# A change to a kernel

A Trainium2 kernel in raw Bass. Each change is traced through the code before it is run; then its result is given, and at the end why.

## The inputs

The reference program's inputs, by name, type and shape:

~~~text
L0_attn_input_seq_embs: float32 [1, 2048, 256]
L0_attn_Wq: float32 [256, 256]
L0_attn_Wk: float32 [256, 256]
L0_attn_Wv: float32 [256, 256]
L0_ffn_w_ln1: float32 [256]
L0_ffn_wq: float32 [256, 256]
L0_ffn_bq: float32 [256]
L0_ffn_wk: float32 [256, 256]
L0_ffn_bk: float32 [256]
L0_ffn_wv: float32 [256, 256]
L0_ffn_bv: float32 [256]
L0_ffn_wo: float32 [256, 256]
L0_ffn_w_ln2: float32 [256]
L0_ffn_w_router: float32 [256, 8]
L0_ffn_w_gate_e: float32 [8, 256, 176]
L0_ffn_w_up_e: float32 [8, 256, 176]
L0_ffn_w_down_e: float32 [8, 176, 256]
L0_ffn_w_sh_gate: float32 [256, 704]
L0_ffn_w_sh_up: float32 [256, 704]
L0_ffn_w_sh_down: float32 [704, 256]
L0_ffn_w_sh_eg: float32 [256, 1]
~~~

## The kernel

This version passes the check below. Parts that the changes do not touch are left out, as marked.

~~~python
from contextlib import ExitStack
import concourse.bass as bass
from concourse import mybir
P = 128
T, D = 2048, 256
H, HD = 16, 16
NT = T // P
CH = 512
NCH = T // CH
KC = D // P
G = 4
NG = H // G
NEXP, MOE_I, SH_I = 8, 176, 704
I_ALL = NEXP * MOE_I + SH_I
NIC = -(-I_ALL // P)
NR = NEXP + 1
LN_EPS, RMS_EPS = 1e-5, 1e-6
THETA = 1000000.0
NEG = -1e30
VC = HD + 1
KROWS = 3 * HD
F32 = mybir.dt.float32
F32R = mybir.dt.float32r
BF16 = mybir.dt.bfloat16
ALU = mybir.AluOpType
ACT = mybir.ActivationFunctionType
AX = mybir.AxisListType
C_ID, C_MMAX, C_MST, C_MA = 0, 128, 256, 384
C_COS = C_MA + H * H
C_SIN = C_COS + NT * 16
C_KEY = C_SIN + NT * 32
C_ALL = C_KEY + NEXP
def score_pieces():
    out = []
    for g in range(NG):
        for c in range(NCH):
            for r in range(CH // P):
                keys = P * (CH // P * c + r + 1)
                for b in range(-(-keys // CH)):
                    w = min(CH, keys - b * CH)
                    diagonal = (b + 1) * CH >= keys
                    for pairs in ([[0, 1]] if 2 * w <= CH else [[0], [1]]):
                        for e in range(2):
                            out.append((g, c, r, pairs, e, b * CH, w, diagonal))
    return out
PIECES = score_pieces()
STEPS = [(g, c, kb) for g in range(NG) for c in range(NCH) for kb in range(CH // P * (c + 1))]
NS = len(STEPS)
NU = NG * NCH
UNIT_FIRST = [STEPS.index((g, c, 0)) for g in range(NG) for c in range(NCH)]
UNIT_LAST = [s - 1 for s in UNIT_FIRST[1:]] + [NS - 1]
PIECE_END = [max(i for i, p in enumerate(PIECES) if p[:2] == (g, c)) + 1 for g in range(NG) for c in range(NCH)]
def pieces_by_step():
    def at(s):
        line = [(0, PIECE_END[1]), (8, PIECE_END[2]), (20, PIECE_END[3])]
        line += [(20 + 40 * g, PIECE_END[4 * g + 3]) for g in range(1, NG)] + [(NS + 1, len(PIECES))]
        for (a, x), (b, y) in zip(line, line[1:]):
            if s <= b:
                return x + -(-(y - x) * (s - a) // (b - a))
    return [at(s) for s in range(NS + 1)]
GIVEN = pieces_by_step()
MAX_STEP = [next((s for s in range(NS) if GIVEN[s + 1] >= e), NS) if GIVEN[0] < e else -1 for e in PIECE_END]
def block_program(nc, x, wproj, bqkv, wln, wo, wr, wmoe, consts, sel, out, sq, sa, sx, sn, sc):
    xv = x.rearrange("(t p) d -> p t d", p=P)
    outv = out.rearrange("(t p) d -> p t d", p=P)
    with ExitStack() as ctx:
        def sb(name, shape, dt, stack=ctx):
            return stack.enter_context(nc.sbuf_tensor(name, shape, dt))
        def ps(name, shape, dt=F32, stack=ctx):
            return stack.enter_context(nc.psum_tensor(name, shape, dt))
        def sem(name):
            return ctx.enter_context(nc.semaphore(name))
# ... lines 73 to 91 left out
        qkp = [sb(f"qkp{b}", [P, 4, 4 * (b + 1), HD], F32, s12) for b in range(4)]
        avp = [sb(f"avp{b}", [P, 4, 4 * (b + 1), HD], F32, s12) for b in range(4)]
        alog = sb("alog", [P, H, H], F32, s12)
# ... lines 95 to 190 left out
        py = [ps(f"py{i}", [P, CH], F32, p3) for i in range(2)]
# ... lines 192 to 233 left out
        nm_step = sem("nm_step")
        nm_ready = sem("nm_ready")
        nt_ready = sem("nt_ready")
        bn = sem("bn")
        nr_ready = sem("nr_ready")
        nr_out = [sem(f"nr_out{i}") for i in range(2)]
        nr_in = [sem(f"nr_in{i}") for i in range(2)]
        st_ready = sem("st_ready")
        exped = sem("exped")
        av_done = sem("av_done")
        o_zero = sem("o_zero")
        o_read = sem("o_read")
        ot_ready = sem("ot_ready")
# ... lines 247 to 249 left out
        a_in = [sem(f"a_in{i}") for i in range(2)]
        a_prod = sem("a_prod")
        a_log = sem("a_log")
        a_masked = sem("a_masked")
# ... lines 254 to 256 left out
        a_sum = sem("a_sum")
# ... lines 258 to 298 left out
        fin = sem("fin")
        def tiles(eng, step):
            for m in range(2):
                step(m, 0)
                step(m, 1)
            with eng.Fori(2, NT // 2 - 1) as m:
                step(m, 0)
                step(m, 1)
            step(NT // 2 - 1, 0)
            step(NT // 2 - 1, 1)
        def at_least(tile, n):
            return not isinstance(tile, int) or tile >= n
        def at_most(tile, n):
            return not isinstance(tile, int) or tile <= n
        misc_uses = {}
        for u in range(NU):
            misc_uses.setdefault(MAX_STEP[u] + 1 if MAX_STEP[u] >= 0 else -1, []).append(("neg", u))
        for u in range(NU):
            misc_uses.setdefault(UNIT_LAST[u] + 1, []).append(("ctx", u))
        misc_order = [use for s in range(-1, NS + 2) for use in misc_uses.get(s, [])]
        a_steps = {}
        for t in range(NT):
            base = t * (NS // NT)
            a_steps.setdefault(base + 2, []).append(("reduce", t))
            a_steps.setdefault(base + 4, []).append(("max", t))
            a_steps.setdefault(base + 6, []).append(("exp", t))
            a_steps.setdefault(base + 8, []).append(("sum", t))
        OUTPUT = {1: "y_copy", 2: "out_a", 3: "out_b"}
        PREPARE = {4: "turn_ctx0", 5: "turn_ctx1", 6: "proj_a", 7: "proj_b", 9: "normalise", 10: "turn_h0",
                   11: "turn_h1", 12: "logits", 13: "turn_logits", 14: "softmax", 15: "top2", 16: "turn_comb"}
        PREP_ORDER = [PREPARE[k] for k in sorted(PREPARE)]
        BANKED = ("turn_ctx0", "turn_ctx1", "proj_a", "proj_b", "turn_h0", "turn_h1", "logits", "turn_logits",
                  "turn_comb", "out_a", "out_b")
        def side_plan():
            plan = [(-1, w, 0) for w in PREP_ORDER]
            for c in range(NCH + 1):
                for ic in range(NIC):
                    if c >= 1 and ic in OUTPUT:
                        plan.append((c * NIC + ic, OUTPUT[ic], c - 1))
                    if c + 1 < NCH and ic in PREPARE:
                        plan.append((c * NIC + ic, PREPARE[ic], c + 1))
            return plan
        SIDE = side_plan()
        side_use = {(w, c): n for n, (w, c) in enumerate((w, c) for _, w, c in SIDE if w in BANKED)}
        M3 = NCH * NIC
        MS_AFTER = 3
        def run_side(step, do):
            for at, w, c in SIDE:
                if at == step:
                    do(w, c)
        block = ctx.enter_context(nc.Block())
        @block.sync
        def _(sp):
# ... lines 352 to 359 left out
            def qk_out(m, par):
                sp.wait_ge(q_lo, 2 * m + par + 1)
                for piece, src in ((0, sth), (1, stl)):
                    sp.dma_start(sq[piece].rearrange("(c p) n -> p c n", p=P)[:, :, bass.ds((2 * m + par) * P, P)],
                                 src[:, par, :, :].bitcast(F32)).then_inc(sq_out[par], 16)
            def step(m, par):
                t = 2 * m + par
                if at_least(t, 1):
                    if par:
                        qk_out(m, 0)
                    else:
                        qk_out(m - 1, 1)
                sp.wait_ge(e_a, t + 1)
                sp.dma_start(sa[bass.ds(t, 1), :, :].rearrange("a p n -> p (a n)"), asb[:, par, :]).then_inc(sa_out[par], 16)
# ... lines 374 to 380 left out
            def load_stack(g):
                for dst, base, order in ((qs, 0, (0, 0, 1)), (ks, D, (0, 1, 0))):
                    for b, piece in enumerate(order):
                        src = sq[piece][base + 64 * g:base + 64 * g + 64, :].rearrange("(s e d) n -> e d s n", s=2, e=2)
                        for e in range(2):
                            rows = slice(KROWS * e + HD * b, KROWS * e + HD * b + HD)
                            into = qs[g % 2][rows, :, e, :] if dst is qs else ks[g % 2][rows, :, :]
                            sp.dma_start(into.bitcast(F32), src[e]).then_inc(stk_in[g % 2], 16)
# ... lines 389 to 392 left out
            def load_a(t):
                if t >= 2:
                    sp.wait_ge(a_done, t - 1)
                sp.dma_start(ain[:, t % 2, :], sa[t]).then_inc(a_in[t % 2], 16)
            sp.wait_ge(sx_out, 16)
            sp.wait_ge(v_done, NT)
            sp.wait_ge(mm_ka, NT)
            load_a(0)
            load_a(1)
            next_a = 2
            for s in range(-1, NS + 3):
                for kind, u in misc_uses.get(s - 1, []) if s > -1 else []:
                    g, c = divmod(u, NCH)
                    if kind == "neg":
                        sp.wait_ge(nr_ready, u + 1)
                        sp.dma_start(sn[u], nmr[:, u % 2, :]).then_inc(nr_out[u % 2], 16)
                        sp.wait_ge(nr_out[u % 2], 16 * (u // 2 + 1))
                        for e in range(2):
                            sp.dma_start(qs[g % 2][2 * KROWS:2 * KROWS + 2, :, e, c * CH:(c + 1) * CH].bitcast(F32),
                                         sn[u, 4 * e:4 * e + 4, :].rearrange("(a b) n -> a b n", a=2)).then_inc(nr_in[u % 2], 16)
                for u in range(NU):
                    if s == UNIT_LAST[u] + 3:
                        g, c = divmod(u, NCH)
                        sp.wait_ge(ctx_ready, u + 1)
                        sp.dma_start(sc[:, 4 * c:4 * c + 4, 64 * g:64 * g + 64], ctxs[:, u % 2, :, :]).then_inc(ctx_out[u % 2], 16)
                        if c == NCH - 1 and g + 2 < NG:
                            sp.wait_ge(av_done, UNIT_LAST[u] + 1)
                            load_stack(g + 2)
                if next_a < NT and s == (next_a - 1) * (NS // NT):
                    load_a(next_a)
                    next_a += 1
            sp.wait_ge(att_end, 4)
            for i in range(2):
                sp.wait_ge(ctx_out[i], 16 * NU // 2)
                sp.wait_ge(nr_in[i], 32 * NU // 2)
            sp.dma_start(woraw[:, :, :], wo.rearrange("(k p) n -> p k n", p=P)).then_inc(ws_in, 16)
            sp.dma_start(wrraw[:, :, :], wr.rearrange("(k p) n -> p k n", p=P)).then_inc(ws_in, 16)
            def load_chunk(c):
                if c >= 1:
                    sp.wait_ge(sd_read, side_use["turn_h1", c - 1] + 1)
                sp.dma_start(ctxin[:, :, :], sc[:, 4 * c:4 * c + 4, :]).then_inc(cx_in, 16)
                sp.dma_start(xin[:, :, :], sx[:, 4 * c:4 * c + 4, :]).then_inc(xr_in, 16)
# ... lines 435 to 441 left out
            for c in range(1, NCH + 1):
                if 2 <= c < NCH:
                    load_chunk(c)
                for n in range(2):
                    sp.wait_ge(out_ready, 2 * (c - 1) + n + 1)
                    t2 = slice(4 * (c - 1) + 2 * n, 4 * (c - 1) + 2 * n + 2)
                    sp.dma_start(outv[:, t2, :], res[:, t2, :]).then_inc(fin, 16)
            sp.wait_ge(fin, 16 * 2 * NCH)
        @block.gpsimd
        def _(pool):
# ... lines 452 to 459 left out
            for c in range(NCH):
                t4 = slice(4 * c, 4 * c + 4)
                pool.wait_ge(stats, c + 1)
                pool.tensor_scalar(tmpr[:, t4], mv[:, t4, 1], LN_EPS, None, ALU.add).then_inc(rs_step, 1)
                pool.wait_ge(rs_step, 4 * c + 1)
                pool.tensor_tensor(rstd[:, t4], tmpr[:, t4], half[:, :], ALU.pow).then_inc(rs_ln, 4)
# ... lines 466 to 469 left out
                pool.wait_ge(rs_step, 4 * c + 3)
                pool.tensor_scalar(tmpr[:, t4], tmpr[:, t4], RMS_EPS, None, ALU.add).then_inc(rs_step, 1)
                pool.wait_ge(rs_step, 4 * c + 4)
                pool.tensor_tensor(rms1[:, t4], tmpr[:, t4], half[:, :], ALU.pow).then_inc(rs_rms, 4)
            pool.wait_ge(b_in, 32)
            pool.wait_ge(c_in, 16)
            def step(m, par):
                t = 2 * m + par
                pool.wait_ge(e_qk, t + 1)
                pool.tensor_tensor(qksb[:, par, :], qksb[:, par, :], bias[:, 0:2 * D], ALU.add).then_inc(biased, 1)
                pool.wait_ge(e_v, t + 1)
                pool.tensor_tensor(v[:, bass.ds(t, 1), :, 0:HD].rearrange("p a h d -> p (a h) d"),
                                   vst[:, par, :].rearrange("p (h d) -> p h d", h=H),
                                   bias[:, 2 * D:3 * D].rearrange("p (h d) -> p h d", h=H), ALU.add).then_inc(v_done, 1)
                pool.wait_ge(biased, t + 1)
                if at_least(t, 2):
# ... lines 486 to 505 left out
            def products(t, m, par):
                pool.wait_ge(a_in[par], 16 * (m + 1))
                if at_least(t, 1):
                    pool.wait_ge(a_log, t)
                for b in range(4):
                    n = 4 * (b + 1)
                    q = ain[:, par, 4 * b * HD:4 * (b + 1) * HD].rearrange("p (h d) -> p h d", d=HD)
                    k = ain[:, par, D:D + n * HD].rearrange("p (g d) -> p g d", d=HD)
                    last = pool.tensor_tensor(qkp[b][:, :, :, :], q.unsqueeze(2).broadcast_to([P, 4, n, HD]),
                                              k.unsqueeze(1).broadcast_to([P, 4, n, HD]), ALU.mult)
                last.then_inc(a_prod, 1)
            TREE_ALL = 4 + 13 + 1
            def token_tile(m, par, last_tile=False):
                t = 2 * m + par
                pool.wait_ge(a_log, t + 1)
                pool.tensor_tensor(amask[:, :, :], alog[:, :, :], mask_a, ALU.add).then_inc(a_masked, 1)
                if not last_tile:
                    products(t + 1, m + par, 1 - par)
# ... lines 524 to 537 left out
                while left:
                    for b in sorted(left):
# ... lines 540 to 545 left out
                        else:
                            dst, lo, hi = (avp[b][:, :, 0:n // 2, :].rearrange("p h g d -> p h (g d)"),
                                           avp[b][:, :, 0:n // 2, :].rearrange("p h g d -> p h (g d)"),
                                           avp[b][:, :, n // 2:n, :].rearrange("p h g d -> p h (g d)"))
                        pool.tensor_tensor(dst, lo, hi, ALU.add).then_inc(a_tree, 1)
                        issued += 1
                        pending[b] = issued
# ... lines 553 to 562 left out
                rt = res[:, bass.ds(t, 1), :].rearrange("p a d -> p (a d)")
                pool.tensor_tensor(rt, rt, ascl[:, :, :].rearrange("p h d -> p (h d)"), ALU.add).then_inc(a_done, 1)
            products(0, 0, 0)
            token_tile(0, 0)
# ... lines 567 to 584 left out
            def mean_squares(c):
                pool.wait_ge(sq_done, c + 1)
                pool.tensor_scalar(msq1[:, :], msq[:, :], 1.0 / D, RMS_EPS, ALU.mult, ALU.add).then_inc(ms_step, 1)
                pool.wait_ge(ms_step, c + 1)
                pool.tensor_tensor(rms2[:, :], msq1[:, :], half3[:, :], ALU.pow).then_inc(r2_ready, 1)
                rt4 = res[:, 4 * c:4 * c + 4, :]
                pool.tensor_tensor(rt4, rt4, x1[:, :, :], ALU.add).then_inc(res_x1, 1)
            for ic in range(NIC):
                pool.wait_ge(m_hi, ic + 1)
# ... lines 594 to 600 left out
        def _(act):
# ... lines 602 to 605 left out
            def hi_of_x(t, par):
                act.wait_ge(tp_ready, t + 1)
                if at_least(t, 2):
                    act.wait_ge(mm_ka, t - 1)
                act.activation(xh[:, par, :, :], tp[:, 0:KC * P].rearrange("p (k n) -> p k n", k=KC), ACT.Copy).then_inc(x_hi, 1)
            def hi_of_q(m, par):
                t = 2 * m + par
                act.wait_ge(qt_ready, t + 1)
                if at_least(m, 1):
                    act.wait_ge(sq_out[par], 32 * m)
                act.activation(sth[:, par, :, :], qt[:, :, :], ACT.Copy).then_inc(q_hi, 1)
            hi_of_x(0, 0)
            act.wait_ge(rs_rms, 4)
            def step(m, par):
                t = 2 * m + par
                if at_most(t, NT - 2):
# ... lines 622 to 637 left out
                if at_least(t, 1):
                    if par:
                        hi_of_q(m, 0)
                    else:
                        hi_of_q(m - 1, 1)
            tiles(act, step)
            hi_of_q(NT // 2 - 1, 1)
            act.wait_ge(q_lo, NT)
            act.wait_ge(v_done, NT)
            act.wait_ge(sx_out, 16)
            for i in range(2):
                act.wait_ge(sa_out[i], 16 * (NT // 2))
                act.wait_ge(sq_out[i], 32 * (NT // 2))
            def exp_pair(s, pr):
                g, c, kb = STEPS[s]
                off = max(0, kb * P - c * CH)
                act.wait_ge(st_ready, 2 * s + pr + 1)
                if s >= 2:
                    act.wait_ge(av_done, s - 1)
                act.activation(pt[:, s % 2, pr, :, off:CH], st[pr][:, :, off:CH], ACT.Exp).then_inc(exped, 1)
            def neg_rows(u):
                act.wait_ge(nt_ready, u + 1)
                if u >= 2:
                    act.wait_ge(nr_out[u % 2], 16 * (u // 2))
                act.activation(nmr[:, u % 2, :], misc[0:8, :], ACT.Copy).then_inc(nr_ready, 1)
            for s in range(-1, NS + 3):
                if 0 <= s < NS:
                    exp_pair(s, 0)
                if s - 1 in UNIT_LAST:
# ... lines 667 to 670 left out
                    act.activation(osb[:, :], o[:, :], ACT.Copy).then_inc(o_read, 1)
                if 0 <= s < NS:
                    exp_pair(s, 1)
                for kind, u in misc_uses.get(s, []):
                    if kind == "neg":
                        neg_rows(u)
                for kind, t in a_steps.get(s, []):
                    if kind == "exp":
                        act.wait_ge(a_shift, t + 1)
                        if t >= 1:
                            act.wait_ge(a_tree, 18 * (t - 1) + 4)
                        act.activation(aexp[:, :, :], ashift[:, :, :], ACT.Exp).then_inc(a_exp, 1)
            act.wait_ge(o_read, NU)
            act.sem_inc(att_end, 1)
            act.wait_ge(att_end, 4)
# ... lines 686 to 688 left out
            def split_weights(ic):
                act.wait_ge(m_in[ic % 2], 16 * (ic // 2 + 1))
                act.activation(mh[ic][:, :, :], mraw[:, ic % 2, :, :], ACT.Copy).then_inc(m_hi, 1)
            def side_act(w, c):
# ... lines 693 to 711 left out
                elif w == "y_copy":
                    act.wait_ge(y_used, NIC * (c + 1))
                    act.wait_ge(res_x1, min(c + 2, NCH))
                    act.wait_ge(hn_ready, min(c + 2, NCH))
                    for f in range(2):
                        last = act.activation(x1[:, 2 * f:2 * f + 2, :].rearrange("p a n -> p (a n)"), py[f][:, :], ACT.Copy)
# ... lines 718 to 740 left out
        def _(dve):
# ... lines 742 to 766 left out
            def normalise(t, par):
                dve.wait_ge(rs_ln, t + 1)
                if at_least(t, 2):
                    dve.wait_ge(tp_ready, t - 1)
                for dst in (xnp[:, par, :], xn[:, bass.ds(t, 1), :].rearrange("p a d -> p (a d)")):
                    last = dve.tensor_scalar(dst, res[:, bass.ds(t, 1), :].rearrange("p a d -> p (a d)"),
                                             mv[:, bass.ds(t, 1), 0], rstd[:, bass.ds(t, 1)], ALU.subtract, ALU.mult)
                last.then_inc(xn_done, 1)
            def lo_of_x(t, par):
                dve.wait_ge(x_hi, t + 1)
                if at_least(t, 2):
                    dve.wait_ge(mm_ka, t - 1)
                dve.tensor_tensor(xl[:, par, :, :], tp[:, 0:KC * P].rearrange("p (k n) -> p k n", k=KC),
                                  xh[:, par, :, :].bitcast(F32), ALU.subtract).then_inc(x_lo, 1)
            def lo_of_q(m, par):
                t = 2 * m + par
                dve.wait_ge(q_hi, t + 1)
                dve.tensor_tensor(stl[:, par, :, :], qt[:, :, :], sth[:, par, :, :].bitcast(F32), ALU.subtract).then_inc(q_lo, 1)
            normalise(0, 0)
            normalise(1, 1)
            lo_of_x(0, 0)
            def step(m, par):
                t = 2 * m + par
                if at_most(t, NT - 3):
# ... lines 791 to 802 left out
                if at_least(t, 2):
                    dve.wait_ge(qt_ready, t - 1)
                dve.tensor_tensor(qkr[:, par, :], rt1[:, par, :], rt2[:, par, :], ALU.add).then_inc(roped, 1)
                if at_least(t, 1):
                    if par:
                        lo_of_q(m, 0)
                    else:
                        lo_of_q(m - 1, 1)
            tiles(dve, step)
            lo_of_q(NT // 2 - 1, 1)
            dve.wait_ge(mm_ka, NT)
            dve.wait_ge(v_done, NT)
            dve.wait_ge(sx_out, 16)
            for i in range(2):
                dve.wait_ge(sa_out[i], 16 * (NT // 2))
                dve.wait_ge(sq_out[i], 32 * (NT // 2))
            dve.memset(alog[:, :, :], 0.0).then_inc(a_sum, 1)
            def take_max(i):
                g, c, r, pairs, e, k0, w, _ = PIECES[i]
                dve.wait_ge(mx_ready, i + 1)
                u = g * NCH + c
                if u >= 2:
                    dve.wait_ge(nm_step, 2 * (u - 2) + 1)
                dve.tensor_reduce(mxp[:, u % 2, r, pairs[0]:pairs[-1] + 1, e, k0 // CH],
                                  mx[i % 2][:, 0:w * len(pairs)].rearrange("p (s k) -> p s k", k=w),
                                  AX.X, ALU.max).then_inc(mx_read, 1)
            def negate(u):
                g, c = divmod(u, NCH)
                dve.wait_ge(mx_read, PIECE_END[u])
                if u >= 1:
                    dve.wait_ge(nm_ready, u)
                dve.tensor_reduce(nmx[:, :, :, :], mxp[:, u % 2, :, :, :, 0:c + 1], AX.X, ALU.max, negate=True).then_inc(nm_step, 1)
                dve.wait_ge(nm_step, 2 * u + 1)
                if u >= 2:
                    dve.wait_ge(nt_ready, u - 1)
                dst = nmt[:, u % 2, :, :].rearrange("p r (e a s) -> p r e a s", e=2, a=2)
                src = nmx[:, :, :, :].rearrange("p r s e -> p r e s")
                dve.tensor_copy(dst[:, :, :, 0, :], src).then_inc(nm_step, 1)
                dve.wait_ge(nm_step, 2 * u + 2)
                dve.tensor_tensor(dst[:, :, :, 1, :], src, dst[:, :, :, 0, :].bitcast(F32), ALU.subtract).then_inc(nm_ready, 1)
            def context(u):
                dve.wait_ge(ot_ready, u + 1)
                if u >= 1:
                    dve.wait_ge(ctx_ready, u)
                ov = misc[:, :].rearrange("p (r j d) -> p r j d", r=CH // P, j=G)
                dve.reciprocal(orec[:, :, :], ov[:, :, :, HD]).then_inc(o_rec, 1)
                dve.wait_ge(o_rec, u + 1)
                if u >= 2:
                    dve.wait_ge(ctx_out[u % 2], 16 * (u // 2))
                dve.tensor_tensor(ctxs[:, u % 2, :, :].rearrange("p r (j d) -> p r j d", j=G), ov[:, :, :, 0:HD],
                                  orec[:, :, :].unsqueeze(3).broadcast_to([P, CH // P, G, HD]),
                                  ALU.mult).then_inc(ctx_ready, 1)
            def over_heads(kind, t):
                if kind == "reduce":
                    dve.wait_ge(a_prod, t + 1)
                    if t >= 1:
                        dve.wait_ge(a_masked, t)
                    else:
                        dve.wait_ge(a_sum, 1)
                    for b in range(4):
                        last = dve.tensor_reduce(alog[:, 4 * b:4 * b + 4, 0:4 * (b + 1)], qkp[b][:, :, :, :], AX.X, ALU.add)
                    last.then_inc(a_log, 1)
                elif kind == "max":
                    dve.wait_ge(a_masked, t + 1)
                    dve.tensor_reduce(amx[:, :], amask[:, :, :], AX.X, ALU.max).then_inc(a_max, 1)
                elif kind == "sum":
                    dve.wait_ge(a_exp, t + 1)
                    if t >= 1:
                        dve.wait_ge(a_rec, t)
                    dve.tensor_reduce(asum[:, :], aexp[:, :, :], AX.X, ALU.add).then_inc(a_sum, 1)
                    dve.wait_ge(a_sum, t + 2)
                    if t >= 1:
                        dve.wait_ge(a_done, t)
                    dve.reciprocal(arec[:, :], asum[:, :]).then_inc(a_rec, 1)
            done = 0
            for s in range(-1, NS + 4):
                upto = GIVEN[0] if s < 0 else GIVEN[min(s + 1, NS)]
                while done < upto:
                    take_max(done)
                    done += 1
                for kind, u in misc_uses.get(s - 1, []) if s >= 0 else []:
                    if kind == "ctx":
                        context(u)
                for u in range(NU):
                    if MAX_STEP[u] == s:
                        negate(u)
                for kind, t in a_steps.get(s, []):
                    if kind != "exp":
                        over_heads(kind, t)
            dve.wait_ge(ctx_ready, NU)
            dve.sem_inc(att_end, 1)
            dve.wait_ge(att_end, 4)
            dve.memset(combt[:, :, :], 0.0)
            dve.memset(cbt[:, :, :], 0.0).then_inc(c3_set, 1)
            steps = [0]
            def small(ins):
                ins.then_inc(rt_step, 1)
                steps[0] += 1
                dve.wait_ge(rt_step, steps[0])
            def side_dve(w, c):
# ... lines 903 to 908 left out
                elif w in ("proj_a", "proj_b"):
                    r = slice(0, 2) if w == "proj_a" else slice(2, 4)
                    dve.wait_ge(sd_ready, use + 1)
                    dve.wait_ge(xr_in, 16 * (c + 1))
                    if c >= 1:
# ... lines 914 to 916 left out
                    dve.tensor_tensor(x1[:, r, :], side[:, :].rearrange("p (r n) -> p r n", r=2), xin[:, r, :],
                                      ALU.add).then_inc(sd_read, 1)
                    if w == "proj_b":
                        dve.wait_ge(sd_read, use + 1)
                        if c >= 1:
                            dve.wait_ge(r2_ready, c)
# ... lines 923 to 939 left out
                elif w == "turn_logits":
                    dve.wait_ge(sd_ready, use + 1)
                    if c >= 1:
                        dve.wait_ge(cb_ready, c)
                    dve.tensor_copy(lt[:, :, :], side[:, 0:64].rearrange("p (r n) -> p r n", r=4)[:, :, 0:NR]).then_inc(sd_read, 1)
                    dve.wait_ge(sd_read, use + 1)
                    small(dve.tensor_reduce(rs4["mx"][:, :], lt[:, :, 0:NEXP], AX.X, ALU.max))
                    dve.tensor_tensor(rt["d"][:, :, :], lt[:, :, 0:NEXP], rs4["mx"][:, :].unsqueeze(2).broadcast_to([P, 4, NEXP]),
# ... lines 948 to 952 left out
                    small(dve.tensor_reduce(rs4["sum"][:, :], rt["e"][:, :, :], AX.X, ALU.add))
# ... lines 954 to 975 left out
                elif w in ("out_a", "out_b"):
                    t2 = slice(4 * c + 2 * (w == "out_b"), 4 * c + 2 * (w == "out_b") + 2)
                    dve.wait_ge(sd_ready, use + 1)
                    dve.wait_ge(res_x1, c + 1)
                    dve.tensor_tensor(res[:, t2, :], res[:, t2, :], side[:, :].rearrange("p (r n) -> p r n", r=2),
                                      ALU.add).then_inc(sd_read, 1)
                    dve.wait_ge(sd_read, use + 1)
                    dve.sem_inc(out_ready, 1)
            run_side(-1, side_dve)
            for n in range(M3 + 4):
                if n < M3:
# ... lines 987 to 989 left out
                    dve.scalar_tensor_tensor(out=act_f[:, n % 2, :], in0=th[:, n % 2, :], scalar=1.0, in1=pg[n % 2][:, :],
                                             op0=ALU.add, op1=ALU.mult).then_inc(act_step, 1)
                    dve.wait_ge(act_step, 3 * n + 1)
                    dve.wait_ge(u_ready, n + 1)
# ... lines 994 to 1003 left out
        def _(pe):
            def three(dst, a_hi, a_lo, b_hi, b_lo, k):
                pe.matmul(dst, a_hi, b_hi, start=(k == 0), stop=False)
                pe.matmul(dst, a_hi, b_lo, start=False, stop=False)
                return pe.matmul(dst, a_lo, b_hi, start=False, stop=(k == KC - 1))
            def turn_x(t, par):
                pe.wait_ge(xn_done, t + 1)
                if at_least(t, 1):
                    pe.wait_ge(x_lo, t)
                for k in range(KC):
                    last = pe.transpose(tp[:, k * P:(k + 1) * P], xnp[:, par, k * P:(k + 1) * P], ident)
                last.then_inc(tp_ready, 1)
            def turn_q(t, par):
                pe.wait_ge(roped, t + 1)
                if at_least(t, 1):
                    pe.wait_ge(q_lo, t)
                for f in range(4):
                    last = pe.transpose(qt[:, f, :], qkr[:, par, f * P:(f + 1) * P], ident)
                last.then_inc(qt_ready, 1)
            pe.wait_ge(c_in, 16)
            turn_x(0, 0)
            def step(m, par):
                t = 2 * m + par
                if at_most(t, NT - 2):
# ... lines 1028 to 1031 left out
                for n, (dst, done) in enumerate(((pqk, mm_qk), (pva, mm_va), (pka, mm_ka))):
# ... lines 1033 to 1035 left out
                    for k in range(KC):
                        last = three(dst[par][:, :], xh[:, par, k, :], xl[:, par, k, :], wh[:, k, w], wl[:, k, w], k)
                    last.then_inc(done, 1)
                if at_least(t, 1):
                    turn_q(t - 1, 1 - par)
            tiles(pe, step)
            turn_q(NT - 1, 1)
            pe.wait_ge(q_lo, NT)
            pe.wait_ge(e_a, NT)
            pe.wait_ge(cst_bf, 1)
            pe.wait_ge(v_ones, 1)
            pe.wait_ge(v_done, NT)
            def max_piece(i):
                g, c, r, pairs, e, k0, w, diagonal = PIECES[i]
                if i >= 2:
                    pe.wait_ge(mx_read, i - 1)
                q0 = c * CH + r * P
                for n, pair in enumerate(pairs):
                    last = pe.matmul(mx[i % 2][:, n * w:(n + 1) * w], qs[g % 2][0:2 * KROWS, pair, e, q0:q0 + P],
                                     ks[g % 2][0:2 * KROWS, pair, k0:k0 + w], start=True, stop=not diagonal)
                    if diagonal:
                        last = pe.matmul(mx[i % 2][:, (n + 1) * w - P:(n + 1) * w], identb[:, :], mmaxb[:, :],
                                         start=False, stop=True)
                last.then_inc(mx_ready, 1)
            def scores(s, pr):
                g, c, kb = STEPS[s]
                off = max(0, kb * P - c * CH)
                if s >= 1:
                    pe.wait_ge(exped, 2 * s + pr - 1)
                for e in range(2):
                    diagonal = kb * P >= c * CH
                    last = pe.matmul(st[pr][:, e, off:CH], ks[g % 2][:, pr, kb * P:(kb + 1) * P],
                                     qs[g % 2][:, pr, e, c * CH + off:(c + 1) * CH], start=True, stop=not diagonal)
                    if diagonal:
                        last = pe.matmul(st[pr][:, e, off:off + P], identb[:, :], mstb[:, :], start=False, stop=True)
                last.then_inc(st_ready, 1)
            def weigh(s):
                g, c, kb = STEPS[s]
                off = max(0, kb * P - c * CH)
                u = g * NCH + c
                pe.wait_ge(exped, 2 * s + 2)
                if kb == 0 and u >= 1:
                    pe.wait_ge(o_read, u)
                for j in range(G):
                    last = pe.matmul(o[32 * j:32 * j + VC, off:CH], v[:, kb, 4 * g + j, :],
                                     pt[:, s % 2, j // 2, j % 2, off:CH], start=(kb == 0), stop=(kb == 4 * c + 3))
                last.then_inc(av_done, 1)
            def misc_use(kind, u, before):
                if before:
                    pe.wait_ge(nr_ready if before[0] == "neg" else ctx_ready, before[1] + 1)
                if kind == "neg":
                    pe.wait_ge(nm_ready, u + 1)
                    for r in range(CH // P):
                        last = pe.transpose(misc[0:8, r * P:(r + 1) * P], nmt[:, u % 2, r, :].bitcast(F32), ident)
                    last.then_inc(nt_ready, 1)
                else:
                    pe.wait_ge(o_read, u + 1)
                    for r in range(CH // P):
                        last = pe.transpose(misc[:, r * P:(r + 1) * P], osb[:, r * P:(r + 1) * P], ident)
                    last.then_inc(ot_ready, 1)
            def before_scores(s):
                g, c, kb = STEPS[s]
                u = g * NCH + c
                if kb == 0:
                    pe.wait_ge(nr_in[u % 2], 32 * (u // 2 + 1))
            def give(upto):
                while given[0] < upto:
                    i = given[0]
                    g = PIECES[i][0]
                    if i == 0 or PIECES[i - 1][0] != g:
                        pe.wait_ge(stk_in[g % 2], 16 * 12 * (g // 2 + 1))
                    max_piece(i)
                    given[0] += 1
            given = [0]
            before = None
            pe.matmul(o[:, :], zb[:, 0:P], zb[:, :], start=True, stop=True).then_inc(o_zero, 1)
            give(GIVEN[0])
            for use in misc_uses.get(-1, []):
                misc_use(*use, before)
                before = use
            before_scores(0)
            scores(0, 0)
            scores(0, 1)
            for s in range(NS + 2):
                upto = GIVEN[min(s + 1, NS)]
                mid = given[0] + (upto - given[0]) // 2
                if s < NS - 1:
                    before_scores(s + 1)
                    scores(s + 1, 0)
                give(mid)
                if s < NS - 1:
                    scores(s + 1, 1)
                give(upto)
                if s < NS:
                    weigh(s)
                for use in misc_uses.get(s, []):
                    misc_use(*use, before)
                    before = use
            pe.wait_ge(ctx_ready, NU)
            pe.sem_inc(att_end, 1)
            pe.wait_ge(att_end, 4)
            def side_pe(w, c):
                if w not in BANKED:
                    return
                use = side_use[w, c]
                if use:
                    pe.wait_ge(sd_read, use)
                if w in ("turn_ctx0", "turn_ctx1", "turn_h0", "turn_h1"):
                    k = int(w[-1])
# ... lines 1145 to 1174 left out
            def down(n):
                c, ic = divmod(n, NIC)
                pe.wait_ge(al_ready, n + 1)
                if ic == 0 and c >= 1:
                    pe.wait_ge(y_read, c)
                for f in range(2):
                    for i, (a, b) in enumerate(((mh, act_h), (mh, act_l), (ml, act_h))):
                        last = pe.matmul(py[f][:, :], a[ic][:, 4 + f, :], b[:, n % 2, :],
                                         start=(ic == 0 and i == 0), stop=(ic == NIC - 1 and i == 2))
                last.then_inc(y_used, 1)
# ... lines 1185 to 1187 left out
            for n in range(M3 + 4):
# ... lines 1189 to 1191 left out
                if n < M3:
# ... lines 1193 to 1196 left out
                    for dst, at, done in ((pg, 0, g_ready), (pu, 2, u_ready)):
                        for k in range(KC):
                            last = three(dst[n % 2][:, :], mh[ic][:, at + k, :], ml[ic][:, at + k, :],
                                         hth[:, c % 2, k, :], htl[:, c % 2, k, :], k)
                        last.then_inc(done, 1)
                    if ic == 0:
                        pe.wait_ge(sd_read, side_use["turn_comb", c] + 1)
# ... lines 1204 to 1207 left out
def kernel(**inputs):
# ... lines 1209 to 1242 left out
    sel = np.tile((owner[None, :] == np.arange(NR)[:, None]).astype(np.float32), (3, 1))
# ... lines 1244 to 1246 left out
    io = {n: nc.dram_tensor(n, v.shape, mybir.dt.from_np(v.dtype), kind="ExternalInput").ap() for n, v in arrays.items()}
    io["out"] = nc.dram_tensor("out", (T, D), F32, kind="ExternalOutput").ap()
    for name, shape in (("sq", (2, 2 * D, T)), ("sa", (NT, P, 3 * D)), ("sx", (P, NT, D)), ("sn", (NU, 8, CH)), ("sc", (P, NT, D))):
        io[name] = nc.dram_tensor(name, shape, F32, kind="Internal").ap()
# ... lines 1251 to 1254 left out
~~~

## The check

Each version is built for the chip and then run in the instruction-level simulator with its race detector on. The run must end, and the outputs must be finite and agree with the reference within bounds. A version can fail by a data race, a semaphore race, a deadlock, NaN or inf, wrong values, a read of memory that it has not written, or a refusal by the build. The simulator fills memory that was never written with NaN and refuses most reads of bytes that still belong to an earlier tile.

## Change 1, to the kernel above

~~~diff
--- before.py
+++ after.py
@@ -30,36 +30,49 @@
 C_SIN = C_COS + NT * 16
 C_KEY = C_SIN + NT * 32
 C_ALL = C_KEY + NEXP
+UNITS = [(g, c) for g in range(NG) for c in (range(NCH) if g < NG - 1 else reversed(range(NCH)))]
+NU = len(UNITS)
 def score_pieces():
     out = []
-    for g in range(NG):
-        for c in range(NCH):
-            for r in range(CH // P):
-                keys = P * (CH // P * c + r + 1)
-                for b in range(-(-keys // CH)):
-                    w = min(CH, keys - b * CH)
-                    diagonal = (b + 1) * CH >= keys
-                    for pairs in ([[0, 1]] if 2 * w <= CH else [[0], [1]]):
-                        for e in range(2):
-                            out.append((g, c, r, pairs, e, b * CH, w, diagonal))
+    for u, (g, c) in enumerate(UNITS):
+        for r in range(CH // P):
+            keys = P * (CH // P * c + r + 1)
+            for b in range(-(-keys // CH)):
+                w = min(CH, keys - b * CH)
+                diagonal = (b + 1) * CH >= keys
+                for pairs in ([[0, 1]] if 2 * w <= CH else [[0], [1]]):
+                    for e in range(2):
+                        out.append((u, r, pairs, e, b * CH, w, diagonal))
     return out
 PIECES = score_pieces()
-STEPS = [(g, c, kb) for g in range(NG) for c in range(NCH) for kb in range(CH // P * (c + 1))]
+STEPS = [(u, kb) for u, (g, c) in enumerate(UNITS) for kb in range(CH // P * (c + 1))]
 NS = len(STEPS)
-NU = NG * NCH
-UNIT_FIRST = [STEPS.index((g, c, 0)) for g in range(NG) for c in range(NCH)]
+UNIT_FIRST = [STEPS.index((u, 0)) for u in range(NU)]
 UNIT_LAST = [s - 1 for s in UNIT_FIRST[1:]] + [NS - 1]
-PIECE_END = [max(i for i, p in enumerate(PIECES) if p[:2] == (g, c)) + 1 for g in range(NG) for c in range(NCH)]
-def pieces_by_step():
-    def at(s):
-        line = [(0, PIECE_END[1]), (8, PIECE_END[2]), (20, PIECE_END[3])]
-        line += [(20 + 40 * g, PIECE_END[4 * g + 3]) for g in range(1, NG)] + [(NS + 1, len(PIECES))]
-        for (a, x), (b, y) in zip(line, line[1:]):
-            if s <= b:
-                return x + -(-(y - x) * (s - a) // (b - a))
-    return [at(s) for s in range(NS + 1)]
-GIVEN = pieces_by_step()
-MAX_STEP = [next((s for s in range(NS) if GIVEN[s + 1] >= e), NS) if GIVEN[0] < e else -1 for e in PIECE_END]
+PIECE_END = [max(i for i, p in enumerate(PIECES) if p[0] == u) + 1 for u in range(NU)]
+GAPS, LEAD = 3, 4
+def first_key_column(s):
+    u, kb = STEPS[s]
+    return max(0, kb * P - UNITS[u][1] * CH)
+def pieces_by_gap():
+    cost = [p[5] * len(p[2]) + 100 for p in PIECES]
+    share = [0.25, 0.25, 0.5]
+    given = [[0] * GAPS for _ in range(NS)]
+    i, owed = len(PIECES), 0.0
+    for s in reversed(range(NS)):
+        for gap in reversed(range(GAPS)):
+            given[s][gap] = i
+            owed += RATE * share[gap] * 4 * (CH - first_key_column(s))
+            while i and (owed > 0):
+                if s > UNIT_FIRST[PIECES[i - 1][0]] - LEAD:
+                    owed = min(owed, 0.0)
+                    break
+                i -= 1
+                owed -= cost[i]
+    return i, given
+RATE = 1.1
+AHEAD, GIVEN = pieces_by_gap()
+MAX_STEP = [-1 if AHEAD >= e else next(s for s in range(NS) if GIVEN[s][-1] >= e) for e in PIECE_END]
 def block_program(nc, x, wproj, bqkv, wln, wo, wr, wmoe, consts, sel, out, sq, sa, sx, sn, sc):
     xv = x.rearrange("(t p) d -> p t d", p=P)
     outv = out.rearrange("(t p) d -> p t d", p=P)
@@ -316,13 +329,13 @@
         for u in range(NU):
             misc_uses.setdefault(UNIT_LAST[u] + 1, []).append(("ctx", u))
         misc_order = [use for s in range(-1, NS + 2) for use in misc_uses.get(s, [])]
+        MAXIMA, EXPS, SUMS = 4, 5, 6
+        A_STEPS = {0: 0, 1: 1, 2: 2, 3: 3, MAXIMA: 5, EXPS: 8, SUMS: 9}
         a_steps = {}
         for t in range(NT):
             base = t * (NS // NT)
-            a_steps.setdefault(base + 2, []).append(("reduce", t))
-            a_steps.setdefault(base + 4, []).append(("max", t))
-            a_steps.setdefault(base + 6, []).append(("exp", t))
-            a_steps.setdefault(base + 8, []).append(("sum", t))
+            for kind, step in A_STEPS.items():
+                a_steps.setdefault(base + step, []).append((kind, t))
         OUTPUT = {1: "y_copy", 2: "out_a", 3: "out_b"}
         PREPARE = {4: "turn_ctx0", 5: "turn_ctx1", 6: "proj_a", 7: "proj_b", 9: "normalise", 10: "turn_h0",
                    11: "turn_h1", 12: "logits", 13: "turn_logits", 14: "softmax", 15: "top2", 16: "turn_comb"}
@@ -402,7 +415,7 @@
             next_a = 2
             for s in range(-1, NS + 3):
                 for kind, u in misc_uses.get(s - 1, []) if s > -1 else []:
-                    g, c = divmod(u, NCH)
+                    g, c = UNITS[u]
                     if kind == "neg":
                         sp.wait_ge(nr_ready, u + 1)
                         sp.dma_start(sn[u], nmr[:, u % 2, :]).then_inc(nr_out[u % 2], 16)
@@ -412,10 +425,10 @@
                                          sn[u, 4 * e:4 * e + 4, :].rearrange("(a b) n -> a b n", a=2)).then_inc(nr_in[u % 2], 16)
                 for u in range(NU):
                     if s == UNIT_LAST[u] + 3:
-                        g, c = divmod(u, NCH)
+                        g, c = UNITS[u]
                         sp.wait_ge(ctx_ready, u + 1)
                         sp.dma_start(sc[:, 4 * c:4 * c + 4, 64 * g:64 * g + 64], ctxs[:, u % 2, :, :]).then_inc(ctx_out[u % 2], 16)
-                        if c == NCH - 1 and g + 2 < NG:
+                        if u % NCH == NCH - 1 and g + 2 < NG:
                             sp.wait_ge(av_done, UNIT_LAST[u] + 1)
                             load_stack(g + 2)
                 if next_a < NT and s == (next_a - 1) * (NS // NT):
@@ -649,8 +662,7 @@
                 act.wait_ge(sa_out[i], 16 * (NT // 2))
                 act.wait_ge(sq_out[i], 32 * (NT // 2))
             def exp_pair(s, pr):
-                g, c, kb = STEPS[s]
-                off = max(0, kb * P - c * CH)
+                off = first_key_column(s)
                 act.wait_ge(st_ready, 2 * s + pr + 1)
                 if s >= 2:
                     act.wait_ge(av_done, s - 1)
@@ -675,7 +687,7 @@
                     if kind == "neg":
                         neg_rows(u)
                 for kind, t in a_steps.get(s, []):
-                    if kind == "exp":
+                    if kind == EXPS:
                         act.wait_ge(a_shift, t + 1)
                         if t >= 1:
                             act.wait_ge(a_tree, 18 * (t - 1) + 4)
@@ -818,16 +830,15 @@
                 dve.wait_ge(sq_out[i], 32 * (NT // 2))
             dve.memset(alog[:, :, :], 0.0).then_inc(a_sum, 1)
             def take_max(i):
-                g, c, r, pairs, e, k0, w, _ = PIECES[i]
+                u, r, pairs, e, k0, w, _ = PIECES[i]
                 dve.wait_ge(mx_ready, i + 1)
-                u = g * NCH + c
                 if u >= 2:
                     dve.wait_ge(nm_step, 2 * (u - 2) + 1)
                 dve.tensor_reduce(mxp[:, u % 2, r, pairs[0]:pairs[-1] + 1, e, k0 // CH],
                                   mx[i % 2][:, 0:w * len(pairs)].rearrange("p (s k) -> p s k", k=w),
                                   AX.X, ALU.max).then_inc(mx_read, 1)
             def negate(u):
-                g, c = divmod(u, NCH)
+                c = UNITS[u][1]
                 dve.wait_ge(mx_read, PIECE_END[u])
                 if u >= 1:
                     dve.wait_ge(nm_ready, u)
@@ -853,19 +864,20 @@
                                   orec[:, :, :].unsqueeze(3).broadcast_to([P, CH // P, G, HD]),
                                   ALU.mult).then_inc(ctx_ready, 1)
             def over_heads(kind, t):
-                if kind == "reduce":
-                    dve.wait_ge(a_prod, t + 1)
-                    if t >= 1:
-                        dve.wait_ge(a_masked, t)
-                    else:
-                        dve.wait_ge(a_sum, 1)
-                    for b in range(4):
-                        last = dve.tensor_reduce(alog[:, 4 * b:4 * b + 4, 0:4 * (b + 1)], qkp[b][:, :, :, :], AX.X, ALU.add)
-                    last.then_inc(a_log, 1)
-                elif kind == "max":
+                if kind < 4:
+                    if kind == 0:
+                        dve.wait_ge(a_prod, t + 1)
+                        if t >= 1:
+                            dve.wait_ge(a_masked, t)
+                        else:
+                            dve.wait_ge(a_sum, 1)
+                    ins = dve.tensor_reduce(alog[:, 4 * kind:4 * kind + 4, 0:4 * (kind + 1)], qkp[kind][:, :, :, :], AX.X, ALU.add)
+                    if kind == 3:
+                        ins.then_inc(a_log, 1)
+                elif kind == MAXIMA:
                     dve.wait_ge(a_masked, t + 1)
                     dve.tensor_reduce(amx[:, :], amask[:, :, :], AX.X, ALU.max).then_inc(a_max, 1)
-                elif kind == "sum":
+                elif kind == SUMS:
                     dve.wait_ge(a_exp, t + 1)
                     if t >= 1:
                         dve.wait_ge(a_rec, t)
@@ -875,20 +887,25 @@
                         dve.wait_ge(a_done, t)
                     dve.reciprocal(arec[:, :], asum[:, :]).then_inc(a_rec, 1)
             done = 0
-            for s in range(-1, NS + 4):
-                upto = GIVEN[0] if s < 0 else GIVEN[min(s + 1, NS)]
+            def take_maxima(upto):
+                nonlocal done
                 while done < upto:
                     take_max(done)
                     done += 1
-                for kind, u in misc_uses.get(s - 1, []) if s >= 0 else []:
+                    if done in PIECE_END:
+                        negate(PIECE_END.index(done))
+            take_maxima(AHEAD)
+            for s in range(NS + 4):
+                if s < NS:
+                    take_maxima(GIVEN[s][1])
+                for kind, u in misc_uses.get(s - 1, []):
                     if kind == "ctx":
                         context(u)
-                for u in range(NU):
-                    if MAX_STEP[u] == s:
-                        negate(u)
                 for kind, t in a_steps.get(s, []):
-                    if kind != "exp":
+                    if kind != EXPS:
                         over_heads(kind, t)
+                if s < NS:
+                    take_maxima(GIVEN[s][2])
             dve.wait_ge(ctx_ready, NU)
             dve.sem_inc(att_end, 1)
             dve.wait_ge(att_end, 4)
@@ -1046,7 +1063,8 @@
             pe.wait_ge(v_ones, 1)
             pe.wait_ge(v_done, NT)
             def max_piece(i):
-                g, c, r, pairs, e, k0, w, diagonal = PIECES[i]
+                u, r, pairs, e, k0, w, diagonal = PIECES[i]
+                g, c = UNITS[u]
                 if i >= 2:
                     pe.wait_ge(mx_read, i - 1)
                 q0 = c * CH + r * P
@@ -1058,8 +1076,9 @@
                                          start=False, stop=True)
                 last.then_inc(mx_ready, 1)
             def scores(s, pr):
-                g, c, kb = STEPS[s]
-                off = max(0, kb * P - c * CH)
+                u, kb = STEPS[s]
+                g, c = UNITS[u]
+                off = first_key_column(s)
                 if s >= 1:
                     pe.wait_ge(exped, 2 * s + pr - 1)
                 for e in range(2):
@@ -1070,9 +1089,9 @@
                         last = pe.matmul(st[pr][:, e, off:off + P], identb[:, :], mstb[:, :], start=False, stop=True)
                 last.then_inc(st_ready, 1)
             def weigh(s):
-                g, c, kb = STEPS[s]
-                off = max(0, kb * P - c * CH)
-                u = g * NCH + c
+                u, kb = STEPS[s]
+                g, c = UNITS[u]
+                off = first_key_column(s)
                 pe.wait_ge(exped, 2 * s + 2)
                 if kb == 0 and u >= 1:
                     pe.wait_ge(o_read, u)
@@ -1094,40 +1113,41 @@
                         last = pe.transpose(misc[:, r * P:(r + 1) * P], osb[:, r * P:(r + 1) * P], ident)
                     last.then_inc(ot_ready, 1)
             def before_scores(s):
-                g, c, kb = STEPS[s]
-                u = g * NCH + c
+                u, kb = STEPS[s]
                 if kb == 0:
                     pe.wait_ge(nr_in[u % 2], 32 * (u // 2 + 1))
             def give(upto):
                 while given[0] < upto:
                     i = given[0]
-                    g = PIECES[i][0]
-                    if i == 0 or PIECES[i - 1][0] != g:
+                    g = UNITS[PIECES[i][0]][0]
+                    if i == 0 or UNITS[PIECES[i - 1][0]][0] != g:
                         pe.wait_ge(stk_in[g % 2], 16 * 12 * (g // 2 + 1))
                     max_piece(i)
                     given[0] += 1
             given = [0]
             before = None
             pe.matmul(o[:, :], zb[:, 0:P], zb[:, :], start=True, stop=True).then_inc(o_zero, 1)
-            give(GIVEN[0])
             for use in misc_uses.get(-1, []):
+                give(min(PIECE_END[use[1]] + 2, AHEAD))
                 misc_use(*use, before)
                 before = use
+            give(AHEAD)
             before_scores(0)
             scores(0, 0)
             scores(0, 1)
             for s in range(NS + 2):
-                upto = GIVEN[min(s + 1, NS)]
-                mid = given[0] + (upto - given[0]) // 2
                 if s < NS - 1:
                     before_scores(s + 1)
                     scores(s + 1, 0)
-                give(mid)
+                if s < NS:
+                    give(GIVEN[s][0])
                 if s < NS - 1:
                     scores(s + 1, 1)
-                give(upto)
+                if s < NS:
+                    give(GIVEN[s][1])
                 if s < NS:
                     weigh(s)
+                    give(GIVEN[s][2])
                 for use in misc_uses.get(s, []):
                     misc_use(*use, before)
                     before = use
~~~

### Trace

1. The hunks, in order.
- Constants: `UNITS` makes group 3 run c = 3,2,1,0; `PIECES` and `STEPS` carry u; `GIVEN` becomes a table per step and gap, with `AHEAD` pieces before step 0; `MAX_STEP` follows it.
- `a_steps`: kinds become 0 to 6, at offsets 0,1,2,3,5,8,9.
- sync: g, c come from `UNITS[u]`; the stack reload test becomes `u % NCH == NCH - 1`. Touches sn, qs, sc, nr_out, nr_in, ctx_out, stk_in.
- scalar: off comes from `first_key_column`; the exp kind is renamed.
- vector: `take_max` and `negate` index by u; `over_heads` is split per b; `negate` runs inside `take_maxima`.
- tensor: `max_piece`, `scores`, `weigh` and `give` index by u; the prologue interleaves `give` with `misc_use`; three gaps per step.

2. Unit tables. Lengths are 4,8,12,16 for groups 0 to 2, then 16,12,8,4. UNIT_FIRST is 0,4,12,24,40,44,52,64,80,84,92,104,120,136,148,156 and NS = 160 stays. The accumulation in `weigh` stops at `kb == 4 * c + 3`, which is the last kb of each unit in either order. sc is written at columns of c and g, so each block is still written once.

3. Piece schedule by hand. Cost per unit is columns plus 100 per piece: c=0 gives 5120+1200 = 6320; c=1 gives 13312+2800 = 16112; c=2 gives 21504+4400 = 25904; c=3 gives 29696+6000 = 35696. One group costs 84032. A full step supplies 1.1·2048 = 2253; the four diagonal steps of a unit supply 5632 together. A group of steps supplies 76595.
Going backward, unit 15 may be issued at step 152 at the latest, unit 14 at 144, unit 13 at 132 and unit 12 at 116 (`s > UNIT_FIRST[...] - LEAD` breaks). Unit 13 ends its backward walk near 121, so its lag does not pass to unit 12.
From 116 down: unit 12 reaches 99, unit 11 about 80, unit 10 about 67, unit 9 about 59, unit 8 about 56, unit 7 about 36, unit 6 about 24, unit 5 about 15, unit 4 about 13. Unit 3 takes all the rest.
Check by sums: units 3 to 12 cost 35696 + 168064 + 35696 = 239456. Steps 0 to 116 supply 229786 less 3379 = 226407. About 13049 of unit 3 is left over, so `AHEAD` holds all of units 0, 1, 2 and part of unit 3.

4. Does a group's pieces start before its stack is loaded? Group 2 starts near step 56; the sync queue reaches `load_stack(2)` at loop 42 after `av_done` 40. Group 3 starts near 99; its load is at loop 82. `pe.wait_ge(stk_in[g % 2], 16 * 12 * (g // 2 + 1))` can be met, with no cycle.

5. Can the inlined `negate` deadlock? `negate(2)` waits `nt_ready` 1. In the prologue the tensor engine gives PIECE_END[0]+2, whose last piece waits `mx_read` of PIECE_END[0], reached before `negate(0)`. It then transposes unit 0 and raises nt_ready. Next comes PIECE_END[1]+2, and `misc_use` waits nr_ready 1, which the scalar queue gives in its loop -1. Later units end several steps apart, so nt_ready of u-2 is raised before `negate(u)` blocks. mxp and nmx are guarded by nm_step and nm_ready. No cycle here.

6. Vector order against the other queues. At loop s the vector engine needs pieces of gaps 0 and 1, then contexts of PE step s-1, then a_steps. The sum at base+9 waits for the exp in scalar loop base+8, which needs PE step base+7 and pool's shift after the max at base+5. The sync load of tile t at loop 10(t-1) waits for the tile t-2 sum at vector loop 10(t-1)-1. From unit 1 on, neg rows come at UNIT_FIRST-3 or earlier, and the PE waits for them at UNIT_FIRST-1. All of these point backward. The inner lines of token_tile are left out; its semaphores on the printed side keep their counts.

7. `over_heads` kinds 0 to 3: kind 0 carries the waits `a_prod` and `a_masked` or `a_sum`; the increment is on kind 3. The four are on one vector queue, which the Trainium skill's PSUM page calls strict FIFO, and they write disjoint heads of alog. The last one's completion raises a_log as before.

8. Neg-row semaphores with units 0 and 2 both ahead. Is `nr_in[u % 2]` still unambiguous? Since AHEAD covers PIECE_END[2], MAX_STEP of units 0, 1, 2 is -1, and `misc_uses[-1]` is neg 0, neg 1, neg 2. The sync queue at loop 0 handles all three in a row. For u=0 it waits nr_out[0] at 16 and starts two DMAs, each `.then_inc(nr_in[u % 2], 16)`, so nr_in[0] gets 32. For u=2 it waits `nr_ready` 3, sends sn[2], waits nr_out[0] at 32, and starts two more DMAs on nr_in[0]. No line waits for nr_in between them.
The tensor engine, after the prologue's three transposes, waits in `before_scores(0)` for `32 * (u // 2 + 1)` = 32. The semaphore can receive 64 from four DMAs, with no order between unit 0's pair and unit 2's pair.

9. Does something else order them? Scalar `neg_rows(2)` waits only `nr_out[u % 2]` at 16, the store to sn, not the load back into qs. The tensor engine's neg 2 waits `nr_ready` 2. Neither sees nr_in. The Trainium skill's DMA page says that DMAs on one queue are not ordered in completion, and that two DMAs in flight sharing one semaphore can let a wait pass early on the other's increments. For the check, wait 32 can therefore likely be met by part of unit 2's increments too.

10. Did the version before the change have this? There `GIVEN[0]` was PIECE_END[1], so neg 2 came at step 8, after the PE's unit 0 wait. Neg 6 came near step 44, after the unit 4 wait at step 39. The pacing itself kept at most one unit per parity ahead of its wait. In the new schedule unit 6 ends near 36, so neg 6 near 37 also precedes the unit 4 wait at step 39: a second instance, though unit 4's transfers began near step 17.

11. Remaining places. ctx_out and a_in keep one transfer per parity in flight, through ctx_ready with `ctx_out[u % 2]` and through a_done. The stk_in reload of a parity follows that group's last score. PSUM misc turns are guarded by `before`.

12. Weighing. Values and ordering of the new unit order hold, and no deadlock appears. The fault is the shared nr_in[0]: unit 2's increments are unordered with the wait for unit 0, in the very first score step and by the static schedule. A stale qs read would only be its consequence. The forecast is a semaphore race, with doubt only over whether the detector treats the sync queue's DMAs as ordered.

Verdict before the run: it fails with a semaphore race (chance of passing: 16 in 100).

### Result

The version failed with a semaphore race.

~~~text
SemaphoreRace: PE (I-6930) waits for semaphore $152 nr_in0 >= 32, which can be met by SP (I-189) (incremented it to 16), SP (I-190) (incremented it to 32) and also by SP (I-199) (incremented it to 48), SP (I-200) (incremented it to 64): on hardware the wait may pass after either.
~~~

## Trying a fix

Steps 8 and 9 found this: PE (I-6930) counts SP (I-189) and (I-190) for `nr_in0 >= 32`, while (I-199) and (I-200) belong to unit 2. A repair must order each later unit's increments after its parity predecessor's; one wait in the sync loop also covers step 10's second instance.

~~~diff
--- before.py
+++ after.py
@@ -421,4 +421,6 @@
                         sp.dma_start(sn[u], nmr[:, u % 2, :]).then_inc(nr_out[u % 2], 16)
                         sp.wait_ge(nr_out[u % 2], 16 * (u // 2 + 1))
+                        if u >= 2:
+                            sp.wait_ge(nr_in[u % 2], 32 * (u // 2))
                         for e in range(2):
                             sp.dma_start(qs[g % 2][2 * KROWS:2 * KROWS + 2, :, e, c * CH:(c + 1) * CH].bitcast(F32),
~~~

For unit 2 the sync queue now waits for 32, exactly unit 0's two transfers, so the next two increments follow those that the tensor engine counts. The same holds for every later unit of a parity. The wait needs only transfers that this queue has already started, so it adds no cycle. The remaining doubt is a second fault, hidden so far, in the regrouped vector order or in the pool lines left out. Chance of passing: 86 in 100.

The patched version passed the check.

The run confirms that one added wait, `32 * (u // 2)` on `nr_in[u % 2]`, clears the report and that no second fault stood behind it for the check; the patched version was not run on a chip. It cures the fault. It gives up the overlap of a unit's reload into `qs` with that of its parity predecessor. A wait of that count in `neg_rows`, ahead of `nr_ready`, would likewise order them. The try's "must" is too strict: ordering unit 2's increments after the tensor queue's own wait for unit 0 would also remove the race.

## Why change 1 failed

For a wait for at least a count, an increment that is not counted is safe when it is ordered after the wait or after the counted increments; unit 2's were ordered after neither. The rule comes from the checking tools and fits the message.

Before the change `GIVEN[0]` was `PIECE_END[1]`, so neg 2 came at step 8, behind the tensor queue's wait for unit 0.

The trace in hindsight. The forecast was right. Step 8 decided it. Small slips: step 8's "three transposes" are three `misc_use` calls of four transposes each, 12 in all; step 9's "waits only `nr_out[u % 2]` at 16" omits `act.wait_ge(nt_ready, u + 1)`, here 3, which does not order the load either. The second instance in step 10, units 4 and 6, was not reported (not run alone); in the patched version sync waits for 96 before it issues unit 6's loads, which orders them after unit 4's. The result settles step 12's doubt: for this wait the detector does not treat the increments of the sync queue's DMAs as ordered.

To carry over. When a schedule change lets work run further ahead, count how many DMAs can be in flight on each rotating semaphore before its first wait: a wait for one slot's full count is sound if the next slot's DMAs on that semaphore are issued after that count has been waited for, by the reader, by the issuing queue itself, or by another queue, and where another queue waits, the issuing queue in turn waits for a signal that it raises afterwards, directly or through further queues.
